# A change to a kernel

A Trainium2 kernel in Tile for eight cores. Each change is traced through the code before it is run; then its result is given, and at the end why.

## The inputs

From the reference program:

~~~python
kernel_name = 'mk_vit_tower_cls_d1_tok_img768_r4_4b7ce9'
~~~

The reference program's inputs, by name, type and shape, before any split over the cores:

~~~text
x: bfloat16 [64, 3, 224, 224]
cls_tok: bfloat16 [1, 1, 192]
L0_tok_W_lin: bfloat16 [192, 768]
L0_tok_b_lin: bfloat16 [192]
L0_tok_cls_token: bfloat16 [1, 192]
L0_attn_w_qkv: bfloat16 [576, 192]
L0_attn_w_proj: bfloat16 [192, 192]
L0_attn_b_proj: bfloat16 [192]
L0_ffn_w_in: bfloat16 [1024, 192]
L0_ffn_g_in: bfloat16 [192]
L0_ffn_w_out: bfloat16 [192, 512]
L0_ffn_g_out: bfloat16 [512]
~~~

## The kernel

This version passes the check below.

~~~python
import numpy as np
import ml_dtypes
import concourse.bass as bass
import concourse.tile as tile
from concourse import mybir
from concourse.libnrt import (
    PhysicalAddress,
    get_dma_mask_from_physical,
    logical_to_physical_core_id,
)
F32 = mybir.dt.float32
BF16 = mybir.dt.bfloat16
F16 = mybir.dt.float16
ACT = mybir.ActivationFunctionType
ALU = mybir.AluOpType
AX = mybir.AxisListType
NCORE = 8
NIMG = 8
T = 198
NTOK = NIMG * T
NT = 13
D = 192
HEADS = 12
M16 = 1536.0
LEAD = {"qkv": -0.42, "patch": 3.03, "emb": 0.63, "ffn": 2.23, "tern": 1.43}
NHS = 3
PAIR_US = 0.45
UPPEN = 0.8
PV_US = 0.13
PE_RATE = 1550.0
WEIGHT = {"DVE": 0.6, "ACT": 0.2, "Pool": 0.0}
def input_shard_spec():
    return {}
def _tables():
    ident = np.eye(128, dtype=np.float32)
    inv = 1.0 / 10000.0 ** (np.arange(0, 16, 2, dtype=np.float32) / 16.0)
    fr = np.arange(T, dtype=np.float32)[:, None] * inv[None, :]
    fr = np.repeat(fr, 2, axis=-1)
    blk = np.concatenate([np.cos(fr).T, np.sin(fr).T], 0)
    cs = np.tile(blk, (4, 1)).astype(np.float32)
    dup = np.zeros((128, 128), np.float32)
    for h in range(4):
        for a in range(32):
            for b in range(32):
                if a % 16 == b % 16:
                    dup[h * 32 + a, h * 32 + b] = 1.0
    sel = np.zeros((3, NTOK), np.float32)
    for i in range(NIMG):
        sel[0, i * T] = 1.0
        sel[1, i * T + 1] = 1.0
        sel[2, i * T + 2:(i + 1) * T] = 1.0
    r = np.arange(128)
    bmask = ((r[:, None] // 32 == r[None, :] // 32) & (r[None, :] % 32 < 16)).astype(np.float32)
    bf = np.concatenate([ident, dup, bmask], 1).astype(ml_dtypes.bfloat16)
    return bf, sel.astype(ml_dtypes.bfloat16), ident.astype(np.float16), cs
class Flow:
    LAT = 0.18
    def __init__(self, slots):
        self.free = dict(slots)
        self.threads = []
        self.busy = {}
        self.now = 0.0
        self.n = 0
        self.util = {}
    def spawn(self, gen, prio, at=None):
        th = {"gen": gen, "prio": prio, "ready": self.now if at is None else at, "req": None, "done": False, "rel": (), "seq": self.n}
        self.n += 1
        self.threads.append(th)
        return th
    def _advance(self, th):
        try:
            th["req"] = th["gen"].send(th.pop("choice", None))
        except StopIteration:
            th["done"] = True
            self.threads.remove(th)
    def run(self):
        while self.threads:
            moved = True
            while moved:
                moved = False
                for th in list(self.threads):
                    if th["ready"] <= self.now:
                        if th["rel"]:
                            for k in th["rel"]:
                                self.free[k] += 1
                            th["rel"] = ()
                            moved = True
                        if th["req"] is None:
                            self._advance(th)
                            moved = True
                        elif callable(th["req"]) and th["req"]():
                            th["req"] = None
                            moved = True
                order = sorted((t for t in self.threads if t["ready"] <= self.now and t["req"] is not None and not callable(t["req"])),
                               key=lambda t: (t["prio"], t["seq"]))
                for th in order:
                    eng, us, acq, rel = th["req"]
                    if any(self.free[k] < acq.count(k) for k in acq):
                        continue
                    ways = [(eng, us)] if isinstance(eng, str) else eng
                    eng, us = min(ways, key=lambda w: max(self.busy.get(w[0], 0.0), self.now) + w[1] + (WEIGHT.get(w[0], 0.0) if len(ways) > 1 else 0.0))
                    if self.busy.get(eng, 0.0) > self.now:
                        continue
                    th["choice"] = eng
                    for k in acq:
                        self.free[k] -= 1
                    self.busy[eng] = self.now + us
                    self.util.setdefault(eng, []).append((self.now, self.now + us))
                    th["ready"] = self.now + us + self.LAT
                    th["rel"] = rel
                    th["req"] = None
                    self._advance(th)
                    if th["done"]:
                        tail = {"gen": (_ for _ in ()), "prio": 0, "ready": th["ready"], "req": None, "done": False, "rel": rel, "seq": self.n}
                        self.threads.append(tail)
                    moved = True
                    break
            later = [t["ready"] for t in self.threads if t["ready"] > self.now]
            later += [b for b in self.busy.values() if b > self.now]
            if not later:
                assert not self.threads, [(t["prio"], t["req"]) for t in self.threads][:8]
                break
            self.now = min(later)
def S_(eng, *rest):
    if not isinstance(eng, str):
        rest = (0.0,) + rest
    us, acq, rel = (rest + ((), ()))[:3]
    return (eng, us, tuple(acq), tuple(rel))
def pe(n, cols):
    return n * max(cols, 40) / PE_RATE + 0.01
def act(cols):
    return 0.06 + cols * 0.000833
def dve(cols):
    return 0.07 + cols * 0.00104
def mover(n, bf=False):
    return [("ACT", act(n)), ("DVE", dve(n // 2 if bf else n))]
def mover2(n, bf=False):
    return [("DVE", dve(n // 2 if bf else n)), ("ACT", act(n))]
def rows(t):
    return min(128, NTOK - t * 128)
def kernel(tc, ins, outs):
    nc = tc.nc
    ins = {k: v[tuple(slice(None) for _ in v.shape)] for k, v in ins.items()}
    x = ins["x"]
    out = outs[0][:, :, :].flatten_outer_dims()
    tb, tsel, t16, tcs = _tables()
    tb_d = nc.inline_tensor(tb, name="tab_bf")
    sel_d = nc.inline_tensor(tsel, name="tab_sel")
    t16_d = nc.inline_tensor(t16, name="tab_f16")
    cs_d = nc.inline_tensor(tcs, name="tab_cs")
    recv = nc.dram_tensor("recv_rows", [(NCORE - 1) * NTOK, D], BF16)
    PIECES = [(0, 3), (3, 6), (6, 9), (9, 11), (11, 12), (12, 13)]
    with tc.tile_pool(name="const", bufs=1) as cp, \
            tc.tile_pool(name="patch", bufs=1) as xp, \
            tc.tile_pool(name="work", bufs=2) as wp, \
            tc.tile_pool(name="ffn", bufs=4) as fp, \
            tc.tile_pool(name="small", bufs=6) as sp, \
            tc.tile_pool(name="psum", bufs=1, space=bass.MemoryType.PSUM) as pp:
        TAGS = {"s": (1, 6144), "m": (5, 2048)}
        def bank(dt, name, tag):
            n, size = TAGS[tag]
            return pp.tile([128, size // mybir.dt.size(dt)], dt, tag=tag, bufs=n, name=name)
        def half(dt):
            return bank(dt, "ps_m", "m"), "m"
        def copy(eng, dst, src, add=None):
            if eng == "ACT":
                if add is None:
                    nc.scalar.copy(dst, src)
                else:
                    nc.scalar.activation(dst, src, ACT.Copy, bias=add)
            elif add is None:
                nc.vector.tensor_copy(dst, src)
            else:
                nc.vector.tensor_scalar(out=dst, in0=src, scalar1=add, scalar2=None, op0=ALU.add)
        PG = [(0, 3), (3, 6), (6, 8)]
        xg = [xp.tile([(b - a) * 42, 16 * 224], BF16, name=f"xg{g}") for g, (a, b) in enumerate(PG)]
        def load_x(g, eng):
            ia, ib = PG[g]
            eng.dma_start(out=xg[g][:], in_=x[bass.ds(first + ia, ib - ia)].rearrange("n c (py pi) w -> (n c py) (pi w)", pi=16))
        tabs = cp.tile([128, 384], BF16, name="tabs")
        wl = xp.tile([96, 2, 768], BF16, name="wl")
        wq = xp.tile([96, 6, D], BF16, name="wq")
        wpj = xp.tile([96, 2, D], BF16, name="wpj")
        wi = xp.tile([128, 8, D], BF16, name="wi")
        wo = xp.tile([96, 2, 512], BF16, name="wo")
        cs = cp.tile([128, T], F32, name="cs")
        id16 = cp.tile([128, 128], F16, name="id16")
        selw = cp.tile([128, D], BF16, name="selw")
        sel = cp.tile([128, NTOK], BF16, name="sel")
        wpT = cp.tile([97, 2, D], BF16, name="wpT")
        gin_b = cp.tile([128, D], BF16, name="gin_b")
        gout_b = cp.tile([128, 512], BF16, name="gout_b")
        nc.vector.memset(selw[:], 0.0)
        nc.vector.memset(sel[:], 0.0)
        def load_x0(ih):
            nc.sync.dma_start(
                out=xg[0][:, ih * 1792:(ih + 1) * 1792],
                in_=x[bass.ds(first, 3)].rearrange("n c (py pi) w -> (n c py) (pi w)", pi=16)[:, ih * 1792:(ih + 1) * 1792],
            )
        first = nc.sync.partition_id() * NIMG
        load_x0(0)
        load_x0(1)
        nc.scalar.dma_start(out=tabs[:], in_=tb_d[:, :])
        nc.scalar.dma_start(out=wl[:], in_=ins["L0_tok_W_lin"].rearrange("(a p) f -> p a f", p=96))
        nc.scalar.dma_start(out=selw[0:1, :], in_=ins["cls_tok"].flatten_outer_dims())
        nc.scalar.dma_start(out=selw[1:2, :], in_=ins["L0_tok_cls_token"])
        nc.scalar.dma_start(out=selw[2:3, :], in_=ins["L0_tok_b_lin"].unsqueeze(0))
        nc.scalar.dma_start(out=sel[0:3, :], in_=sel_d[:, :])
        nc.sync.dma_start(out=wq[:], in_=ins["L0_attn_w_qkv"].rearrange("(a p) f -> p a f", p=96))
        nc.sync.dma_start(out=cs[:], in_=cs_d[:, :])
        load_x(1, nc.sync)
        nc.sync.dma_start(out=wi[:], in_=ins["L0_ffn_w_in"].rearrange("(a p) f -> p a f", p=128))
        nc.sync.dma_start(out=wo[:], in_=ins["L0_ffn_w_out"].rearrange("(a p) f -> p a f", p=96))
        nc.sync.dma_start(out=id16[:], in_=t16_d[:, :])
        load_x(2, nc.sync)
        nc.sync.dma_start(out=wpj[:], in_=ins["L0_attn_w_proj"].rearrange("(a p) f -> p a f", p=96))
        nc.sync.dma_start(out=wpT[96:97, 1, :], in_=ins["L0_attn_b_proj"].unsqueeze(0))
        nc.sync.dma_start(out=gin_b[:], in_=ins["L0_ffn_g_in"].unsqueeze(0).broadcast_to((128, D)))
        nc.sync.dma_start(out=gout_b[:], in_=ins["L0_ffn_g_out"].unsqueeze(0).broadcast_to((128, 512)))
        ident = tabs[:, 0:128]
        dupm = tabs[:, 128:256]
        bmask = tabs[:, 256:384]
        ex = cp.tile([128, 4], F32, name="ex")
        nc.vector.memset(ex[:, 0:1], 0.5)
        nc.vector.memset(ex[:, 1:2], -0.5)
        nc.vector.memset(ex[:, 2:3], -4.0)
        ones_f = cp.tile([128, 128], F32, name="ones_f")
        nc.vector.memset(ones_f[:], 1.0)
        obuf = cp.tile([128, NT, D], BF16, name="obuf")
        d_all = cp.tile([128, NIMG, 24, 1], F32, name="d_all")
        shift = cp.tile([128, 1], F32, name="shift")
        flag = cp.tile([1, NCORE, 8], F32, name="flag")
        mine = cp.tile([1, 8], F32, name="mine")
        nc.vector.memset(flag[:], 0.0)
        xT = cp.tile([128, 6, NTOK], BF16, name="xT")
        for i in range(NIMG):
            nc.vector.memset(xT[:, :, i * T:i * T + 2], 0.0)
        zT = cp.tile([96, 2, NTOK], BF16, name="zT")
        h_all = cp.tile([128, NT, D], F32, name="h_all")
        attnT = cp.tile([97, 2, NTOK], BF16, name="attnT")
        va = [cp.tile([99, 2, HEADS, 17], BF16, name=f"va{s}") for s in range(3)]
        wlT = cp.tile([128, 6, D], BF16, name="wlT")
        wqk = cp.tile([96, 2, 768], BF16, name="wqk")
        wv = cp.tile([96, 2, D], BF16, name="wv")
        winT = cp.tile([96, 2, 1024], BF16, name="winT")
        woutT = cp.tile([128, 4, D], BF16, name="woutT")
        wsc = {}
        SLOTS = {"s": 1, "m": 5, "PT": 2, "qkv": 3, "xr": 3, "ffn": 4, "emb": 4}
        flow = Flow(SLOTS)
        done = set()
        def spawn(gen, prio, at=None):
            return flow.spawn(gen, prio, at)
        def join(*ths):
            return lambda: all(t["done"] for t in ths)
        def prep_wlin():
            for hf in range(2):
                yield S_("PE", pe(6, 96), ["s"])
                ps = bank(BF16, "ps_wl", "s")
                for j in range(3):
                    for a in range(2):
                        o = (j * 2 + a) * 96
                        nc.tensor.transpose(ps[:, o:o + 96], wl[:, a, (hf * 3 + j) * 128:(hf * 3 + j + 1) * 128], ident[:96, :96])
                e = yield S_(mover(576, True), [], ["s"])
                copy(e, wlT[:, hf * 3:hf * 3 + 3, :], ps[:, 0:576].rearrange("p (j f) -> p j f", j=3))
            done.add("wl")
        def prep_wqkv():
            for kc in range(2):
                yield S_("PE", pe(6, 96), ["s"])
                ps = bank(BF16, "ps_wq", "s")
                for a in range(6):
                    nc.tensor.transpose(ps[:96, a * 96:(a + 1) * 96], wq[:, a, kc * 96:(kc + 1) * 96], ident[:96, :96])
                src = ps[:96, 0:384].rearrange("p (h d) -> p h d", d=16)
                srcp = ps[:96, 0:384].rearrange("p (h i two) -> p h i two", i=8, two=2)
                dst = wqk[:, kc, :].rearrange("p (h e) -> p h e", e=32)
                dstp = wqk[:, kc, :].rearrange("p (h e i two) -> p h e i two", e=2, i=8, two=2)
                yield S_("ACT", act(384) + act(192))
                nc.scalar.copy(dst[:, :, 0:16], src)
                nc.scalar.activation(dstp[:, :, 1, :, 0], srcp[:, :, :, 1], ACT.Copy, scale=-1.0)
                yield S_("ACT", 2 * act(192), [], ["s"])
                nc.scalar.copy(dstp[:, :, 1, :, 1], srcp[:, :, :, 0])
                nc.scalar.copy(wv[:, kc, :], ps[:96, 384:576])
            done.add("wqkv")
        def prep_bound():
            yield lambda: "wqkv" in done
            rsum = cp.tile([128, 6], F32, name="rsum")
            for part in range(2):
                yield S_("PE", pe(6, 128), ["m"])
                ps = bank(F32, "ps_gram", "m")
                for j in range(3):
                    w = wqk[:, :, (part * 3 + j) * 128:(part * 3 + j + 1) * 128]
                    for kc in range(2):
                        nc.tensor.matmul(ps[:, j * 128:(j + 1) * 128], lhsT=w[:, kc, :], rhs=w[:, kc, :], start=(kc == 0), stop=(kc == 1))
                yield S_("DVE", 1.0, [], ["m"])
                gm = xp.tile([128, 3, 128], F32, name="gm")
                nc.vector.tensor_tensor(out=gm[:], in0=ps[:, 0:384].rearrange("p (j c) -> p j c", j=3), in1=bmask.unsqueeze(1).broadcast_to((128, 3, 128)), op=ALU.mult)
                nc.vector.tensor_reduce(out=rsum[:, part * 3:part * 3 + 3], in_=gm[:], axis=AX.X, op=ALU.add, apply_absolute_value=True)
            yield S_("DVE", 0.4)
            rmx = cp.tile([128, 2], F32, name="rmx")
            nc.vector.tensor_reduce(out=rmx[:, 0:1], in_=rsum[:], axis=AX.X, op=ALU.max)
            diag = xp.tile([128, 128], F32, name="diag")
            nc.vector.tensor_scalar(out=diag[:], in0=ident, scalar1=rmx[:, 0:1], scalar2=None, op0=ALU.mult)
            yield S_("PE", 0.5, ["m"])
            ps, mk = half(F32)
            nc.tensor.matmul(ps[:, 0:128], lhsT=ones_f[:], rhs=diag[:], start=True, stop=True)
            yield S_("DVE", 0.4, [], [mk])
            nc.vector.tensor_reduce(out=rmx[:, 1:2], in_=ps[:, 0:128], axis=AX.X, op=ALU.max)
            nc.vector.tensor_scalar(out=shift[:], in0=rmx[:, 1:2], scalar1=-48.0 * 1.03, scalar2=75.0, op0=ALU.mult, op1=ALU.add)
            nc.vector.tensor_scalar(out=shift[:], in0=shift[:], scalar1=0.0, scalar2=None, op0=ALU.min)
            yield S_("none", 0.0)
            done.add("bound")
        def prep_wproj():
            yield S_("PE", pe(4, 96), ["m"])
            ps, mk = half(BF16)
            for kc in range(2):
                for a in range(2):
                    o = kc * D + a * 96
                    nc.tensor.transpose(ps[:96, o:o + 96], wpj[:, a, kc * 96:(kc + 1) * 96], ident[:96, :96])
            e = yield S_(mover(384, True), [], [mk])
            copy(e, wpT[:96, :, :], ps[:96, 0:2 * D].rearrange("p (k f) -> p k f", k=2))
            done.add("wp")
        def prep_tern(name, w, P, nfree, total):
            n = nfree[0] * nfree[1]
            red = cp.tile([P, 1], F32, name="red" + name)
            junk = xp.tile([P] + nfree, BF16, name="junk" + name)
            yield S_("ACT", act(n) + 0.15)
            nc.scalar.activation(junk[:], w[:], ACT.Abs, accum_out=red[:])
            yield S_("PE", 0.3, ["m"])
            sm, mk = half(F32)
            nc.tensor.matmul(sm[:, 0:1], lhsT=ones_f[:P, :], rhs=red[:], start=True, stop=True)
            sd = cp.tile([128, 1], F32, name="sd" + name)
            sc = cp.tile([128, 1], F32, name="sc" + name)
            ws = cp.tile([128, 1], F32, name="ws" + name)
            yield S_("DVE", 0.3, [], [mk])
            nc.vector.tensor_scalar(out=sd[:], in0=sm[:, 0:1], scalar1=1.0 / total, scalar2=1e-5, op0=ALU.mult, op1=ALU.max)
            nc.vector.reciprocal(sc[:], sd[:])
            nc.vector.tensor_scalar(out=ws[:], in0=sd[:], scalar1=0.5e-5 if name == "i" else 1e-5, scalar2=None, op0=ALU.mult)
            wsc[name] = ws
            q16 = xp.tile([P] + nfree, F16, name="q16" + name)
            yield S_("Pool", 0.2 + n / 960.0)
            nc.gpsimd.tensor_scalar(out=q16[:], in0=w[:], scalar1=sc[:P], scalar2=M16, op0=ALU.mult, op1=ALU.add)
            yield S_("DVE", 0.1 + n / 3800.0)
            nc.vector.tensor_scalar(out=q16[:], in0=q16[:], scalar1=M16 - 1.0, scalar2=M16 + 1.0, op0=ALU.max, op1=ALU.min)
            if name == "i":
                for kc in range(2):
                    for hf in range(2):
                        yield S_("PE", pe(4, 128), ["m"])
                        ps, mk = half(F16)
                        for a in range(4):
                            nc.tensor.transpose(ps[:96, a * 128:(a + 1) * 128], q16[:, hf * 4 + a, kc * 96:(kc + 1) * 96], id16[:])
                        e = yield S_(mover2(512, True), [], [mk])
                        copy(e, winT[:, kc, hf * 512:(hf + 1) * 512], ps[:96, 0:512], -M16)
            else:
                for hf in range(2):
                    yield S_("PE", pe(4, 96), ["m"])
                    ps, mk = half(F16)
                    for j in range(2):
                        for a in range(2):
                            o = j * D + a * 96
                            jj = hf * 2 + j
                            nc.tensor.transpose(ps[:, o:o + 96], q16[:, a, jj * 128:(jj + 1) * 128], id16[:96, :96])
                    e = yield S_(mover2(384, True), [], [mk])
                    copy(e, woutT[:, hf * 2:hf * 2 + 2, :], ps[:, 0:384].rearrange("p (j f) -> p j f", j=2), -M16)
            done.add("w" + name)
        def patch_part(g, ih, ni=None):
            ia = PG[g][0]
            ni = ni or PG[g][1] - ia
            P = ni * 42
            eng = yield S_([("DVE", 0.55)] + ([("Pool", 1.65)] if g else []), ["xr"])
            xr = xp.tile([P, 14, 128], BF16, name="xr", tag="xr", bufs=3)
            (nc.gpsimd if eng == "Pool" else nc.vector).tensor_copy(
                xr[:].rearrange("p px (pi pj) -> p pi px pj", pj=16),
                xg[g][:P, ih * 1792:(ih + 1) * 1792].rearrange("p (pi px pj) -> p pi px pj", pi=8, px=14),
            )
            for ph in range(2):
                yield S_("PE", pe(7, P), ["m"], ["xr"] if ph else [])
                ps = bank(BF16, "ps_x", "m")
                for k in range(7):
                    nc.tensor.transpose(ps[:, k * P:(k + 1) * P], xr[:, ph * 7 + k, :], ident[:P, :P])
                pv = ps[:, 0:7 * P].rearrange("p (k n c y) -> p k n c y", k=7, n=ni, c=3)
                def evac(n, eng):
                    t0 = (ia + n) * T + 2
                    dst = xT[:, :, t0:t0 + 196].rearrange("p (c i) (y q) -> p c i q y", i=2, y=14)
                    d = dst[:, :, ih, ph * 7:ph * 7 + 7, :]
                    s = pv[:, :, n, :, :].rearrange("p k c y -> p c k y")
                    if eng == "ACT":
                        nc.scalar.copy(d, s)
                    else:
                        nc.vector.tensor_copy(d, s)
                def evac_th(n):
                    e = yield S_([("ACT", 0.3), ("DVE", 0.37)])
                    evac(n, e)
                ths = [spawn(evac_th(n), PRIO["patch", g], flow.now + pe(7, P) + 0.2) for n in range(ni)]
                yield join(*ths)
                yield S_("none", 0.0, [], ["m"])
            done.add(("patch", g, ih))
        def embed_tile(t):
            r = rows(t)
            t0 = t * 128
            need = [("patch", g, ih) for g in range(3) for ih in range(2) if PG[g][0] * T < t0 + r and PG[g][1] * T > t0]
            yield lambda: "wl" in done and all(k in done for k in need)
            yield S_("PE", pe(7, 192), ["m", "emb"])
            ps, mk = half(F32)
            nc.tensor.matmul(ps[:r, :D], lhsT=sel[:, t0:t0 + r], rhs=selw[:], start=True, stop=False)
            for j in range(6):
                nc.tensor.matmul(ps[:r, :D], lhsT=xT[:, j, t0:t0 + r], rhs=wlT[:, j, :], start=False, stop=(j == 5))
            h = h_all[:r, t, :]
            e = yield S_(mover(192), [], [mk])
            copy(e, h, ps[:r, :D])
            yield S_("DVE", 0.27)
            st = sp.tile([128, 6], F32, name="st1")
            nc.vector.bn_stats(st[:r], h)
            yield S_("DVE", 0.075)
            mv = sp.tile([128, 2], F32, name="mv1")
            nc.vector.bn_aggr(mv[:r], st[:r])
            yield S_("Pool", 0.15)
            u = sp.tile([128, 1], F32, name="u1")
            nc.gpsimd.tensor_scalar(out=u[:r], in0=mv[:r, 1:2], scalar1=1.0, scalar2=1e-5, op0=ALU.mult, op1=ALU.add)
            yield S_("Pool", 0.5)
            rs = sp.tile([128, 1], F32, name="rs1")
            nc.gpsimd.tensor_tensor(out=rs[:r], in0=u[:r], in1=ex[:r, 1:2], op=ALU.pow)
            e = yield S_([("DVE", 0.29), ("Pool", 1.1)])
            z = fp.tile([128, D], BF16, name="z", bufs=4)
            (nc.gpsimd if e == "Pool" else nc.vector).tensor_scalar(out=z[:r], in0=h, scalar1=mv[:r, 0:1], scalar2=rs[:r], op0=ALU.subtract, op1=ALU.mult)
            yield S_("PE", pe(2, 128), ["m"])
            pt, mk = half(BF16)
            for kc in range(2):
                nc.tensor.transpose(pt[:96, kc * 128:kc * 128 + r], z[:r, kc * 96:(kc + 1) * 96], ident[:r, :r])
            e = yield S_(mover2(256, True), [], [mk, "emb"])
            copy(e, zT[:, :, t0:t0 + r], pt[:96, 0:256].rearrange("p (k q) -> p k q", k=2)[:, :, :r])
            done.add(("z", t))
        qe, ke = {}, {}
        def qkv_part(g, j):
            c0 = g * T
            qk, kd = qkvt[g]
            yield S_("PE", pe(4, T), ["m"])
            ps, mk = half(F32)
            for a in range(2):
                for kc in range(2):
                    nc.tensor.matmul(ps[:, a * T:(a + 1) * T], lhsT=wqk[:, kc, (a * 3 + j) * 128:(a * 3 + j + 1) * 128], rhs=zT[:, kc, c0:c0 + T], start=(kc == 0), stop=(kc == 1))
            yield S_("DVE", 0.48, [], [mk])
            nc.vector.tensor_tensor(out=qk[:, j], in0=ps[:, 0:2 * T].rearrange("p (a t) -> p a t", a=2), in1=cs[:].unsqueeze(1).broadcast_to((128, 2, T)), op=ALU.mult)
            yield S_("PE", pe(1, T), ["m"])
            ps, mk = half(F32)
            nc.tensor.matmul(ps[:, :T], lhsT=dupm, rhs=qk[:, j, 1], start=True, stop=True)
            e = yield S_(mover(T), [], [mk])
            copy(e, kd[:, j, :], ps[:, :T])
            yield S_("none", 0.0)
            done.add(("qk", g, j))
        qkvt = {}
        def qkv_group(g):
            need = [("z", t) for t in range(NT) if t * 128 < (g + 1) * T]
            yield lambda: "wqkv" in done and all(k in done for k in need)
            yield S_("none", 0.0, ["qkv"])
            qk = wp.tile([128, 3, 2, T], BF16, name="qk", bufs=3)
            kd = wp.tile([128, 3, T], BF16, name="kd", bufs=3)
            qkvt[g] = (qk, kd)
            qe[g], ke[g] = qk[:, :, 0, :], kd
            ths = [spawn(qkv_part(g, j), PRIO["qkv", g]) for j in range(3)]
            yield join(*ths)
        def attn_image(i):
            g = i
            need = [("z", t) for t in range(NT) if t * 128 < (i + 1) * T]
            yield lambda: ("qk", g, 0) in done
            yield S_("none", 0.0, ["PT"])
            PT = wp.tile([99, HEADS, 2, T], BF16, name="PT")
            v_ = va[i % 3]
            expd = set()
            def scores(h0):
                yield lambda: "bound" in done and all(("qk", g, c) in done for c in (h0 // 4, (h0 + 2) // 4))
                yield S_("PE", PAIR_US, ["s"], ["qkv"] if h0 + 3 == HEADS else [])
                s_ps = bank(F32, "ps_s", "s")
                for hf in range(2):
                    for k in range(3):
                        h = h0 + k
                        b = 32 * (h % 4)
                        nc.tensor.matmul(
                            s_ps[:99, k * 512 + hf * T:k * 512 + (hf + 1) * T],
                            lhsT=ke[g][b:b + 32, h // 4, hf * 99:hf * 99 + 99],
                            rhs=qe[g][b:b + 32, h // 4, :],
                            start=True, stop=True,
                        )
                yield S_("ACT", 0.15 + act(1188), [], ["s"])
                nc.scalar.activation(
                    PT[:, h0:h0 + 3].rearrange("p h a q -> p h (a q)"),
                    s_ps[:99, :].rearrange("p (k c) -> p k c", k=3)[:, :, 0:2 * T],
                    ACT.Exp, scale=0.25, bias=shift[:99, :],
                )
                yield S_("none", 0.0)
                expd.update(range(h0, h0 + 3))
            for h in range(0, HEADS, NHS):
                spawn(scores(h), PRIO["attn", i])
            yield S_("PE", pe(4, 192), ["m"])
            ps, mk = half(F32)
            for hf in range(2):
                c0 = i * T + hf * 99
                for kc in range(2):
                    nc.tensor.matmul(ps[:99, hf * D:(hf + 1) * D], lhsT=zT[:, kc, c0:c0 + 99], rhs=wv[:, kc, :], start=(kc == 0), stop=(kc == 1))
            e = yield S_(mover(384), [], [mk])
            copy(e, v_[:, :, :, 0:16], ps[:99, 0:2 * D].rearrange("p (a h d) -> p a h d", a=2, d=16))
            pv = None
            for h0 in range(0, HEADS, NHS):
                yield lambda: all(h in expd for h in range(h0, h0 + NHS))
                yield S_("PE", PV_US * NHS + 0.05, ["m"] if pv is None else [])
                if pv is None:
                    pv, mkv = half(F32)
                for h in range(h0, h0 + NHS):
                    for qt in range(2):
                        o = qt * 204 + h * 17
                        for hf in range(2):
                            nc.tensor.matmul(pv[:, o:o + 17], lhsT=PT[:, h, hf, qt * 70:qt * 70 + 128], rhs=v_[:, hf, h, :], start=(hf == 0), stop=(hf == 1))
            yield S_("DVE", 0.09)
            pvv = pv[:, 0:408].rearrange("p (h e) -> p h e", e=17)
            at = wp.tile([128, 2, D], BF16, name="at")
            R = wp.tile([128, 24, 1], F32, name="R")
            den = d_all[:, i]
            nc.vector.tensor_scalar(out=den, in0=pvv[:, :, 16:17], scalar1=1e-30, scalar2=None, op0=ALU.max)
            yield S_("DVE", 0.27)
            nc.vector.reciprocal(R[:], den)
            yield S_("DVE", 0.47, [], [mkv, "PT"])
            nc.vector.tensor_tensor(out=at[:].rearrange("p a (h d) -> p (a h) d", d=16), in0=pvv[:, :, 0:16], in1=R[:].broadcast_to((128, 24, 16)), op=ALU.mult)
            yield S_("PE", pe(4, 128), ["m"])
            pt, mk = half(BF16)
            for kc in range(2):
                for qt in range(2):
                    o = (kc * 2 + qt) * 128
                    nc.tensor.transpose(pt[:96, o:o + 128], at[:, qt, kc * 96:(kc + 1) * 96], ident[:])
            ptv = pt[:96, 0:512].rearrange("p (k a q) -> p k a q", k=2, a=2)
            e = yield S_(mover2(198, True))
            copy(e, attnT[:96, :, i * T:i * T + 99], ptv[:, :, 0, 0:99])
            e = yield S_(mover2(198, True), [], [mk])
            copy(e, attnT[:96, :, i * T + 99:(i + 1) * T], ptv[:, :, 1, 29:128])
            yield S_("none", 0.0)
            done.add(("attn", i))
        def attn_max(i):
            q_t, kd = qe[i], ke[i]
            v_ = va[0]
            for hf in range(2):
                yield S_("PE", 0.1, ["m"])
                ps, mk = half(F32)
                c0 = i * T + hf * 99
                for kc in range(2):
                    nc.tensor.matmul(ps[:99, :D], lhsT=zT[:, kc, c0:c0 + 99], rhs=wv[:, kc, :], start=(kc == 0), stop=(kc == 1))
                yield S_("ACT", 0.1, [], [mk])
                nc.scalar.copy(v_[:, hf, :, 0:16], ps[:99, :D].rearrange("p (h d) -> p h d", d=16))
            at = wp.tile([128, 2, D], BF16, name="at")
            for qt in range(2):
                for h in range(HEADS):
                    b = 32 * (h % 4)
                    yield S_("PE", 0.1, ["s"])
                    s_ps = bank(F32, "ps_s", "s")
                    nc.tensor.matmul(s_ps[:, :T], lhsT=q_t[b:b + 32, h // 4, qt * 70:qt * 70 + 128], rhs=kd[b:b + 32, h // 4, :], start=True, stop=True)
                    nmx = sp.tile([128, 1], F32, name="nmx", bufs=2)
                    den = sp.tile([128, 1], F32, name="den", bufs=2)
                    P_ = wp.tile([128, T], BF16, name="P_", bufs=1)
                    PT_ = wp.tile([99, 2, 128], BF16, name="PT_", bufs=1)
                    nc.vector.tensor_reduce(out=nmx[:], in_=s_ps[:, :T], axis=AX.X, op=ALU.max)
                    nc.vector.tensor_scalar(out=nmx[:], in0=nmx[:], scalar1=-0.25, scalar2=None, op0=ALU.mult)
                    yield S_("ACT", 0.1, [], ["s"])
                    nc.scalar.activation(P_[:], s_ps[:, :T], ACT.Exp, scale=0.25, bias=nmx[:], accum_out=den[:])
                    yield S_("PE", 0.1, ["m"])
                    pt, mk = half(BF16)
                    for hf in range(2):
                        nc.tensor.transpose(pt[:99, hf * 128:(hf + 1) * 128], P_[:, hf * 99:hf * 99 + 99], ident[:])
                    yield S_("DVE", 0.1, [], [mk])
                    nc.vector.tensor_copy(PT_[:], pt[:99, 0:256].rearrange("p (k q) -> p k q", k=2))
                    yield S_("PE", 0.1, ["m"])
                    po, mk = half(F32)
                    for hf in range(2):
                        nc.tensor.matmul(po[:, 0:16], lhsT=PT_[:, hf, :], rhs=v_[:, hf, h, 0:16], start=(hf == 0), stop=(hf == 1))
                    yield S_("DVE", 0.1, [], [mk])
                    nc.vector.reciprocal(den[:], den[:])
                    nc.vector.tensor_scalar(out=at[:, qt, h * 16:(h + 1) * 16], in0=po[:, 0:16], scalar1=den[:], scalar2=None, op0=ALU.mult)
                yield S_("PE", 0.1, ["m"])
                pt, mk = half(BF16)
                for kc in range(2):
                    nc.tensor.transpose(pt[:96, kc * 128:(kc + 1) * 128], at[:, qt, kc * 96:(kc + 1) * 96], ident[:])
                yield S_("DVE", 0.1, [], [mk])
                a0 = 0 if qt == 0 else 29
                nc.vector.tensor_copy(attnT[:96, :, i * T + qt * 99:i * T + qt * 99 + 99], pt[:96, 0:256].rearrange("p (k q) -> p k q", k=2)[:, :, a0:a0 + 99])
        def ffn_tile(t):
            r = rows(t)
            t0 = t * 128
            prio = PRIO["ffn", t]
            need = [("attn", i) for i in range(NIMG) if i * T < t0 + r and (i + 1) * T > t0] + ["wp", "wi", "wo"]
            yield lambda: all(k in done for k in need)
            yield S_("PE", pe(2, 192), ["m", "ffn"])
            wsc_i, wsc_o = wsc["i"], wsc["o"]
            ps, mk = half(F32)
            nc.tensor.matmul(ps[:r, :D], lhsT=attnT[:96, 0, t0:t0 + r], rhs=wpT[:96, 0, :], start=True, stop=False)
            nc.tensor.matmul(ps[:r, :D], lhsT=attnT[:97, 1, t0:t0 + r], rhs=wpT[:97, 1, :], start=False, stop=True)
            yield S_("DVE", 0.27, [], [mk])
            h1 = fp.tile([128, D], F32, name="h1")
            nc.vector.tensor_tensor(out=h1[:r], in0=ps[:r, :D], in1=h_all[:r, t, :], op=ALU.add)
            yield S_("DVE", 0.27)
            st = sp.tile([128, 6], F32, name="st2")
            nc.vector.bn_stats(st[:r], h1[:r])
            yield S_("DVE", 0.075)
            mv = sp.tile([128, 2], F32, name="mv2")
            nc.vector.bn_aggr(mv[:r], st[:r])
            u = sp.tile([128, 1], F32, name="u2")
            tcc = sp.tile([128, 2], F32, name="tcc")
            def side1():
                yield S_("Pool", 0.15)
                nc.gpsimd.tensor_scalar(out=u[:r], in0=mv[:r, 1:2], scalar1=1e-10 * (1 + 1e-6), scalar2=1e-21, op0=ALU.mult, op1=ALU.add)
                yield S_("Pool", 0.66)
                nc.gpsimd.tensor_tensor(out=tcc[:r], in0=u[:r].broadcast_to((r, 2)), in1=ex[:r, 0:2], op=ALU.pow)
            s1 = spawn(side1(), prio, flow.now + 0.075 + Flow.LAT)
            yield S_("DVE", 0.33)
            hc = fp.tile([128, D], F32, name="hc")
            nc.vector.scalar_tensor_tensor(out=hc[:r], in0=h1[:r], scalar=mv[:r, 0:1], in1=gin_b[:r], op0=ALU.subtract, op1=ALU.mult)
            yield S_("DVE", 0.27)
            A = sp.tile([128, 1], F32, name="A1")
            nc.vector.tensor_reduce(out=A[:r], in_=hc[:r], axis=AX.X, op=ALU.max, apply_absolute_value=True)
            yield join(s1)
            yield S_("DVE", 0.13)
            Bs = sp.tile([128, 1], F32, name="Bs")
            nc.vector.tensor_scalar(out=Bs[:r], in0=A[:r], scalar1=tcc[:r, 0:1], scalar2=1.0 / 127.0, op0=ALU.max, op1=ALU.mult)
            hb = sp.tile([128, 1], F32, name="hb")
            b4 = sp.tile([128, 1], F32, name="b4")
            w2 = sp.tile([128, 1], F32, name="w2")
            def side2():
                yield S_("DVE", 0.19)
                nc.vector.tensor_scalar(out=hb[:r], in0=Bs[:r], scalar1=tcc[:r, 1:2], scalar2=wsc_i[:r], op0=ALU.mult, op1=ALU.mult)
            def side3():
                yield S_("Pool", 0.5)
                nc.gpsimd.tensor_tensor(out=b4[:r], in0=hb[:r], in1=ex[:r, 2:3], op=ALU.pow)
                yield S_("Pool", 0.18)
                nc.gpsimd.tensor_scalar(out=w2[:r], in0=b4[:r], scalar1=4e-16 / 16.0, scalar2=1e30, op0=ALU.mult, op1=ALU.min)
            s2 = spawn(side2(), prio + 0.01, flow.now + 0.13 + Flow.LAT)
            yield S_("DVE", 0.075)
            rB = sp.tile([128, 1], F32, name="rB")
            nc.vector.reciprocal(rB[:r], Bs[:r])
            e = yield S_([("DVE", 0.23), ("Pool", 0.4)])
            q1 = fp.tile([128, D], F16, name="q1")
            (nc.gpsimd if e == "Pool" else nc.vector).tensor_scalar(out=q1[:r], in0=hc[:r], scalar1=rB[:r], scalar2=M16, op0=ALU.mult, op1=ALU.add)
            yield S_("PE", pe(2, 128), ["m"])
            pt, mk = half(F16)
            for kc in range(2):
                nc.tensor.transpose(pt[:96, kc * 128:kc * 128 + r], q1[:r, kc * 96:(kc + 1) * 96], id16[:r, :r])
            e = yield S_(mover2(256, True), [], [mk])
            q1T = fp.tile([96, 2, 128], BF16, name="q1T")
            copy(e, q1T[:, :, :r], pt[:96, 0:256].rearrange("p (k q) -> p k q", k=2)[:, :, :r], -M16)
            yield join(s2)
            s3 = spawn(side3(), prio)
            yield S_("PE", pe(4, 512), ["m", "m"])
            gt = bank(F32, "ps_gt", "m")
            up = bank(F32, "ps_up", "m")
            for kc in range(2):
                nc.tensor.matmul(gt[:r, :], lhsT=q1T[:, kc, :r], rhs=winT[:, kc, 512:1024], start=(kc == 0), stop=(kc == 1))
            for kc in range(2):
                nc.tensor.matmul(up[:r, :], lhsT=q1T[:, kc, :r], rhs=winT[:, kc, 0:512], start=(kc == 0), stop=(kc == 1))
            yield S_("ACT", act(512) + 0.1)
            th = fp.tile([128, 512], F32, name="th")
            nc.scalar.activation(th[:r], gt[:r, :], ACT.Tanh, scale=hb[:r])
            yield S_("DVE", 0.6, [], ["m"])
            y1 = fp.tile([128, 512], F32, name="y1")
            nc.vector.scalar_tensor_tensor(out=y1[:r], in0=th[:r], scalar=1.0, in1=gt[:r, :], op0=ALU.add, op1=ALU.mult)
            e = yield S_([("DVE", 0.6), ("ACT", 0.49 + UPPEN)], [], ["m"])
            y2 = fp.tile([128, 512], F32, name="y2")
            if e == "ACT":
                ups = fp.tile([128, 512], F32, name="ups", bufs=2)
                nc.scalar.copy(ups[:r], up[:r, :])
                yield S_("Pool", 1.1)
                nc.gpsimd.tensor_tensor(out=y2[:r], in0=y1[:r], in1=ups[:r], op=ALU.mult)
            else:
                nc.vector.tensor_tensor(out=y2[:r], in0=y1[:r], in1=up[:r, :], op=ALU.mult)
            y3 = th
            A2 = sp.tile([128, 1], F32, name="A2")
            def side4():
                e = yield S_([("Pool", 1.1), ("DVE", 0.6)])
                (nc.gpsimd if e == "Pool" else nc.vector).tensor_tensor(out=y3[:r], in0=y2[:r], in1=gout_b[:r], op=ALU.mult)
                yield S_("DVE", 0.6)
                nc.vector.tensor_reduce(out=A2[:r], in_=y3[:r], axis=AX.X, op=ALU.max, apply_absolute_value=True)
            s4 = spawn(side4(), prio, flow.now + (1.1 if e == "ACT" else 0.6) + Flow.LAT)
            yield S_("ACT", 0.62)
            sq = fp.tile([128, 512], BF16, name="sq", bufs=2)
            SS = sp.tile([128, 1], F32, name="SS")
            nc.scalar.activation(sq[:r], y2[:r], ACT.Square, accum_out=SS[:r])
            yield join(s3)
            yield S_("DVE", 0.13)
            u2 = sp.tile([128, 1], F32, name="u3")
            nc.vector.tensor_scalar(out=u2[:r], in0=SS[:r], scalar1=1e-10 / 512.0, scalar2=w2[:r], op0=ALU.mult, op1=ALU.add)
            yield S_("Pool", 0.66)
            tc2 = sp.tile([128, 2], F32, name="tc2")
            nc.gpsimd.tensor_tensor(out=tc2[:r], in0=u2[:r].broadcast_to((r, 2)), in1=ex[:r, 0:2], op=ALU.pow)
            yield join(s4)
            yield S_("DVE", 0.13)
            Bs2 = sp.tile([128, 1], F32, name="Bs2")
            nc.vector.tensor_scalar(out=Bs2[:r], in0=A2[:r], scalar1=tc2[:r, 0:1], scalar2=1.0 / 127.0, op0=ALU.max, op1=ALU.mult)
            gam = sp.tile([128, 1], F32, name="gam")
            def side5():
                yield S_("DVE", 0.19)
                nc.vector.tensor_scalar(out=gam[:r], in0=Bs2[:r], scalar1=tc2[:r, 1:2], scalar2=wsc_o[:r], op0=ALU.mult, op1=ALU.mult)
            s5 = spawn(side5(), prio + 0.01, flow.now + 0.13 + Flow.LAT)
            yield S_("DVE", 0.075)
            rB2 = sp.tile([128, 1], F32, name="rB2")
            nc.vector.reciprocal(rB2[:r], Bs2[:r])
            e = yield S_([("Pool", 0.66), ("DVE", 0.45)])
            q2 = fp.tile([128, 512], F16, name="q2")
            (nc.gpsimd if e == "Pool" else nc.vector).tensor_scalar(out=q2[:r], in0=y3[:r], scalar1=rB2[:r], scalar2=M16, op0=ALU.mult, op1=ALU.add)
            yield S_("PE", pe(4, 128), ["m"])
            pt2, mk = half(F16)
            for j in range(4):
                nc.tensor.transpose(pt2[:, j * 128:j * 128 + r], q2[:r, j * 128:(j + 1) * 128], id16[:r, :r])
            e = yield S_(mover(512, True), [], [mk])
            q2T = fp.tile([128, 4, 128], BF16, name="q2T")
            copy(e, q2T[:, :, :r], pt2[:, 0:512].rearrange("p (j q) -> p j q", j=4)[:, :, :r], -M16)
            yield S_("PE", pe(4, 192), ["m"])
            po, mk = half(F32)
            for j in range(4):
                nc.tensor.matmul(po[:r, :D], lhsT=q2T[:, j, :r], rhs=woutT[:, j, :], start=(j == 0), stop=(j == 3))
            yield join(s5)
            yield S_("DVE", 0.33, [], [mk, "ffn"])
            nc.vector.scalar_tensor_tensor(out=obuf[:r, t, :], in0=po[:r, :D], scalar=gam[:r], in1=h1[:r], op0=ALU.mult, op1=ALU.add)
            yield S_("none", 0.0)
            done.add(("out", t))
        recv_v = recv[:, :]
        def rrows(s, a, b):
            if b == NT:
                return None
            return recv_v[s * NTOK + a * 128:s * NTOK + b * 128, :].rearrange("(t p) f -> p t f", p=128)
        def splits(a, b):
            if b == NT:
                return ([(a, 12)] if a < 12 else []) + [(12, 13)]
            return [(a, b)]
        with tc.collective(replica_groups=[list(range(8))], shared_outs=[recv_v, flag[:]], sems=len(PIECES) + 1) as cc:
            def send(p):
                a, b = PIECES[p]
                for arm in tc.SwitchCoreId([mybir.EngineType.Pool]):
                    r = arm.logical % 8
                    root = logical_to_physical_core_id(arm.logical - r, arm.node_id_4)
                    if r == 0:
                        if p == 0:
                            cc.wait_entry_barrier(synchronizes=[])
                        tot = 0
                        for s in range(1, 8):
                            src = logical_to_physical_core_id(arm.logical + s, arm.node_id_4)
                            tot += get_dma_mask_from_physical(src, root).bit_count()
                        cc.wait_inc(cc.sems[p], tot * len(splits(a, b)), acquire=[recv_v])
                        if p == len(PIECES) - 1:
                            cc.wait_inc(cc.sems[p + 1], tot, acquire=[flag[:]])
                    else:
                        pa = PhysicalAddress.from_phys(root)
                        base = (r - 1) * NTOK
                        if p == len(PIECES) - 1:
                            cc.remote_dma(
                                flag[:, r, :], mine[:],
                                remote_sem=cc.sems[p + 1], pid=pa.pnc, routing_id=pa.rid,
                                dma_engine_mask=get_dma_mask_from_physical(arm.pa.phys, root),
                            )
                        for (ta, tb_) in splits(a, b):
                            if ta == 12:
                                k = rows(12)
                                dst = recv_v[base + 1536:base + 1536 + k, :]
                                src_ap = obuf[:k, 12, :]
                            else:
                                dst = recv_v[base + ta * 128:base + tb_ * 128, :].rearrange("(t p) f -> p t f", p=128)
                                src_ap = obuf[:, ta:tb_, :]
                            cc.remote_dma(
                                dst, src_ap,
                                remote_sem=cc.sems[p], pid=pa.pnc, routing_id=pa.rid,
                                dma_engine_mask=get_dma_mask_from_physical(arm.pa.phys, root),
                            )
            def store_piece(p):
                a, b = PIECES[p]
                e = min(b * 128, NTOK)
                for arm in tc.SwitchCoreId([mybir.EngineType.SP]):
                    if arm.logical % 8 == 0:
                        nc.sync.dma_start(
                            out=out[NTOK:, :].rearrange("(s t) f -> s t f", t=NTOK)[:, a * 128:e, :],
                            in_=recv_v.rearrange("(s t) f -> s t f", t=NTOK)[:, a * 128:e, :],
                        )
                for (ta, tb_) in splits(a, b):
                    if ta == 12:
                        nc.scalar.dma_start(out=out[1536:NTOK, :], in_=obuf[:rows(12), 12, :])
                    else:
                        nc.scalar.dma_start(out=out[ta * 128:tb_ * 128, :].rearrange("(t p) f -> p t f", p=128), in_=obuf[:, ta:tb_, :])
            PRIO = {}
            for i in range(NIMG):
                PRIO["attn", i] = float(i)
                PRIO["qkv", i] = i - LEAD["qkv"]
            for g in range(3):
                PRIO["patch", g] = PG[g][0] - LEAD["patch"]
            for t in range(NT):
                PRIO["emb", t] = t * 128 // T - LEAD["emb"]
                PRIO["ffn", t] = ((t * 128 + rows(t) - 1) // T) + LEAD["ffn"]
            def misc():
                yield S_("Pool", 1.5)
                nc.gpsimd.memset(attnT[96:97, 1, :], 1.0)
                for v_ in va:
                    yield S_("Pool", 0.4)
                    nc.gpsimd.memset(v_[:], 1.0)
            def checker():
                yield lambda: all(("attn", i) in done for i in range(NIMG))
                yield S_("DVE", 0.4)
                lim = sp.tile([128, 2], F32, name="lim", bufs=1)
                nc.vector.tensor_reduce(out=lim[:, 0:1], in_=d_all[:].rearrange("p i a e -> p (i a e)"), axis=AX.X, op=ALU.min)
                nc.vector.tensor_scalar(out=lim[:, 1:2], in0=lim[:, 0:1], scalar1=1e-25, scalar2=None, op0=ALU.is_ge)
                yield S_("PE", 0.2, ["m"])
                ps, mk = half(F32)
                nc.tensor.matmul(ps[0:1, 0:1], lhsT=ones_f[:, 0:1], rhs=lim[:, 1:2], start=True, stop=True)
                yield S_("DVE", 0.2, [], [mk])
                nc.vector.memset(mine[:], 0.0)
                nc.vector.tensor_scalar(out=mine[:, 0:1], in0=ps[0:1, 0:1], scalar1=-1.0, scalar2=128.0, op0=ALU.mult, op1=ALU.add)
                yield S_("none", 0.0)
                done.add("check")
            def sender(p):
                a, b = PIECES[p]
                yield lambda: all(("out", t) in done for t in range(a, b)) and (p < len(PIECES) - 1 or "check" in done)
                yield S_("Pool", 0.8)
                send(p)
                store_piece(p)
            spawn(prep_wlin(), -4.0, 5.5)
            spawn(prep_wqkv(), -2.5, 9.0)
            spawn(misc(), -5.0)
            spawn(checker(), 20.0)
            spawn(prep_bound(), -2.2)
            for g in range(3):
                for ih in range(2):
                    spawn(patch_part(g, ih), PRIO["patch", g], (4.2 + 1.4 * ih, 10.0, 14.5)[g])
            spawn(prep_wproj(), LEAD["tern"], 16.0)
            spawn(prep_tern("i", wi, 128, [8, D], 1024 * D), LEAD["tern"], 16.0)
            spawn(prep_tern("o", wo, 96, [2, 512], 512 * D), LEAD["tern"], 16.0)
            for t in range(NT):
                spawn(embed_tile(t), PRIO["emb", t])
            for g in range(NIMG):
                spawn(qkv_group(g), PRIO["qkv", g])
            for i in range(NIMG):
                spawn(attn_image(i), PRIO["attn", i])
            for t in range(NT):
                spawn(ffn_tile(t), PRIO["ffn", t])
            for p in range(len(PIECES)):
                spawn(sender(p), 50.0 + p)
            ET = mybir.EngineType
            with tc.manual_schedule(engines={ET.PE, ET.Activation, ET.DVE, ET.Pool}):
                flow.run()
        tot = cp.tile([1, 1], F32, name="tot")
        toti = cp.tile([1, 1], mybir.dt.int32, name="toti")
        nc.vector.tensor_tensor(out=mine[:], in0=mine[:], in1=flag[:, 1, :], op=ALU.add)
        for r in range(2, NCORE):
            nc.vector.tensor_tensor(out=mine[:], in0=mine[:], in1=flag[:, r, :], op=ALU.add)
        nc.vector.tensor_reduce(out=tot[:], in_=mine[:], axis=AX.X, op=ALU.add)
        nc.vector.tensor_copy(toti[:], tot[:])
        redo = nc.values_load(toti[:], min_val=0, max_val=2048)
        with tc.If(redo != 0):
            nc.vector.memset(attnT[:96, :, :], 0.0)
            nc.vector.memset(zT[:], 0.0)
            nc.vector.memset(xT[:], 0.0)
            with tc.For_i(0, NCORE * NIMG, 1) as img:
                nc.sync.dma_start(out=xg[0][:42, :], in_=x[bass.ds(img, 1)].rearrange("n c (py pi) w -> (n c py) (pi w)", pi=16))
                flow = Flow(SLOTS)
                done.clear()
                done.update({"bound", "wl", "wqkv", "wp", "wi", "wo", ("attn", 1)})
                def image():
                    yield join(*[flow.spawn(patch_part(0, ih, 1), 0.0) for ih in range(2)])
                    yield join(*[flow.spawn(embed_tile(t), 0.0) for t in range(2)])
                    yield join(flow.spawn(qkv_group(0), 0.0))
                    yield join(flow.spawn(attn_max(0), 0.0))
                    done.add(("attn", 0))
                    yield join(*[flow.spawn(ffn_tile(t), 0.0) for t in range(2)])
                flow.spawn(image(), 0.0)
                flow.run()
                nc.sync.dma_start(out=out[bass.ds(img * T, 128), :], in_=obuf[:, 0, :])
                nc.sync.dma_start(out=out[bass.ds(img * T + 128, T - 128), :], in_=obuf[:T - 128, 1, :])
~~~

## The check

Each version is built for the chip and then run in the instruction-level simulator with its race detector on. The run must end, and the outputs must be finite and agree with the reference within bounds. A version can fail by a data race, a semaphore race, a deadlock, NaN or inf, wrong values, a read of memory that it has not written, or a refusal by the build. The simulator fills memory that was never written with NaN and refuses most reads of bytes that still belong to an earlier tile. Tile gives a tile its slot at its first write; tiles of one tag take their slots in the order in which the code first writes them, while other ready work may be reordered; a deadlock over slots is found when the kernel is built.

## Change 1, to the kernel above

~~~diff
--- before.py
+++ after.py
@@ -764,12 +764,10 @@
             def store_piece(p):
                 a, b = PIECES[p]
                 e = min(b * 128, NTOK)
-                for arm in tc.SwitchCoreId([mybir.EngineType.SP]):
-                    if arm.logical % 8 == 0:
-                        nc.sync.dma_start(
-                            out=out[NTOK:, :].rearrange("(s t) f -> s t f", t=NTOK)[:, a * 128:e, :],
-                            in_=recv_v.rearrange("(s t) f -> s t f", t=NTOK)[:, a * 128:e, :],
-                        )
+                nc.sync.dma_start(
+                    out=out[NTOK:, :].rearrange("(s t) f -> s t f", t=NTOK)[:, a * 128:e, :],
+                    in_=recv_v.rearrange("(s t) f -> s t f", t=NTOK)[:, a * 128:e, :],
+                )
                 for (ta, tb_) in splits(a, b):
                     if ta == 12:
                         nc.scalar.dma_start(out=out[1536:NTOK, :], in_=obuf[:rows(12), 12, :])
~~~

### Trace

1. The diff has one hunk, in `store_piece`. It removes `for arm in tc.SwitchCoreId([mybir.EngineType.SP]):` and `if arm.logical % 8 == 0:`. The `nc.sync.dma_start` from `recv_v` to `out[NTOK:, :]` stays with the same slices and now runs on every core. No pool tag, PSUM bank, named semaphore, shape or index changes. The memory involved is DRAM `recv` (7*1584 = 11088 rows by 192, BF16) and rows 1584 onward of `out`.

2. Shapes over the loop: NTOK = 8*198 = 1584. Piece 0 has a=0 and e=384, so the store takes rows 0..383 of each of 7 senders. Piece 3 is (9, 11), giving rows 1152..1407. Piece 5 is (12, 13), with e = min(1664, 1584) = 1584, giving rows 1536..1583. Source and destination views match in all three, and 11088 rows fit after row 1584 of a 64-image output of 12672 rows. Bounds hold.

3. Operand legality: a plain DRAM to DRAM copy issued from SP with no cast or transpose is what the Trainium skill gives as a fit for the hardware descriptor path. The contiguous run is one block of rows per sender, so the descriptor count is nowhere near 65,535 per engine. The build has no visible reason to refuse it.

4. Does core 0 lose an ordering with the removed switch? The wait that protects it is elsewhere, in the Pool arm of `send(p)`: `cc.wait_inc(cc.sems[p], tot * len(splits(a, b)), acquire=[recv_v])`. `sender` calls `send(p)` and then `store_piece(p)`, so the acquire is recorded before the SP read of `recv_v`. The removed block selected a core and contained no wait. For piece 0, `len(splits(0, 3))` is 1; for piece 5, `splits(12, 13)` gives only `[(12, 13)]`, again 1, matching one transfer per sender. Core 0 keeps its order and its values.

5. Does the extra copy collide with the local stores? Those write `out[ta * 128:tb_ * 128, :]` and `out[1536:NTOK, :]`, all below row 1584, while the SP copy writes at or above it. Different pieces write different token rows. The later redo branch also writes `out`, but through dependencies tracked on the same tensor. No unordered pair appears.

6. Who writes `recv` on cores 1..7? It is allocated by `nc.dram_tensor("recv_rows", [(NCORE - 1) * NTOK, D], BF16)` and no line initializes it. The only writes are `cc.remote_dma(dst, src_ap, ... pid=pa.pnc, routing_id=pa.rid)` with `pa = PhysicalAddress.from_phys(root)`. For r=1, base = 0 and the bytes land in core 0's copy; for r=4, base = 4752, again on core 0; for r=7, base = 9504, again on core 0. The target is always `root`, so cores 1..7 keep a `recv` that nobody writes.

7. What do those cores now do? At piece 0, core 1's SP reads rows 0..383 of each of the seven blocks of its own `recv`, every byte never written, and copies them to its `out`. The simulator fills such memory with NaN, and the check lists a read of memory the version has not written as a failure. In the earlier version the guard confined this read to core 0, where the acquire precedes it.

8. Could the read be harmless because only core 0's output is compared? Before the change, core 1 stored its own images 8..15 at `out[0:1584]` and left the remaining rows unwritten, so its output could hardly be compared with the full reference. That weakens a failure through final values on cores 1..7, since no consumer on core 0 reads those bytes. It does not remove the unwritten read itself, which occurs on seven cores on every schedule. Whether a DRAM to DRAM copy of such bytes is stopped at the access is not decided by the printed lines.

9. Weighing: core 0 remains ordered and correct, and the build, semaphores and bounds close. The certain fault is the read of never-written `recv` on cores 1..7, met first at piece 0. A report as NaN on the way is the neighbouring form, and a pass remains possible if only core 0's result is examined. The forecast is a refusal for reading unwritten memory.

Verdict before the run: it reads memory that it has not written, or goes out of bounds (chance of passing: 30 in 100).

### Result

The version produced NaN or inf.

~~~text
concourse.bass_interp.WorkerFailure: Worker process crashed during simulation: 2 (exit code 1), 3 (exit code 1), 5 (exit code 1), 6 (exit code 1)
Worker 2 raised bass_rust.NonfiniteError: recv_rows has 516096 nan elements, 100%
(The other workers' errors are in this exception's `raised`, and on stderr.)
~~~

## Trying a fix

Step 7 found this fault: piece 0 of `recv_rows` holds 7*384*192 = 516096 elements, the message's count, all NaN. The repair tried here supplies written bytes on every core before the collective opens; `selw[16:128, :]` is already zero and needs no new tile.

~~~diff
--- before.py
+++ after.py
@@ -218,4 +218,5 @@
         nc.sync.dma_start(out=gin_b[:], in_=ins["L0_ffn_g_in"].unsqueeze(0).broadcast_to((128, D)))
         nc.sync.dma_start(out=gout_b[:], in_=ins["L0_ffn_g_out"].unsqueeze(0).broadcast_to((128, 512)))
+        nc.sync.dma_start(out=recv[:, :].rearrange("(p t) f -> p t f", p=112), in_=selw[16:128, :].unsqueeze(1).broadcast_to((112, 99, D)))
         ident = tabs[:, 0:128]
         dupm = tabs[:, 128:256]
~~~

The fill covers 112*99 = 11088 rows, all of `recv`, so cores 1..7 copy zeros. On core 0 it must land before the peers' writes; `flag` already relies on that order, since it is cleared before the collective and listed in `shared_outs`. The risk is that a DRAM buffer filled by DMA is not ordered in the same way, or that the padded counts on cores 1..7 fail. Both seem less likely than a pass. Chance of passing: 77 in 100.

The patched version passed the check.

The run confirms that the fill of 11088 rows lands acceptably on core 0, where `flag` is cleared before the collective too; the patched version was not run on a chip. It cures the unwritten read at the cost of one more DMA on every core; on core 0 the peers' writes must now follow that fill, as they already had to follow the clearing of `flag`. "written bytes on every core" asks too much: the peers' sends already fill core 0's `recv`, so cores 1 to 7 alone lacked them.

## Why change 1 failed

The rule that decides the case, that never-written memory holds NaN and a DMA that reads a non-finite value stops the run, comes from the check's text and the message. Before the change, `if arm.logical % 8 == 0:` kept cores 1 to 7 from reading their own `recv`, and core 0 had its `acquire=[recv_v]`.

On a chip the other cores would copy leftover DRAM bytes into `out[NTOK:, :]`, rows that the passing version leaves unwritten there, so only the checker objects (not run).

The trace in hindsight. The forecast was right about the cause, but the report came as NaN, not as a refusal of the access. Steps 6 and 7 decided it. Step 9 is false in "a refusal for reading unwritten memory": the error is a `NonfiniteError` on `recv_rows`, the form it ranked as "neighbouring". Step 8's two doubts are settled: the copy of such bytes is stopped, and a pass through comparing core 0 alone does not happen. The message lists four crashed workers, 2, 3, 5 and 6, so it does not show all seven cores of step 8 reporting. The patched version keeps the copy on every core and passes once `recv` is written there first, which bears the cause out.

To carry over. When a per-core guard around a read is removed, check for every core that was excluded who writes that core's own copy of the buffer; a receive buffer filled only on the root is NaN elsewhere in the simulator.
